# A change to a kernel

A Trainium2 kernel in Tile for eight cores. Each change is traced through the code before it is run; then its result is given, and at the end why.

## The inputs

From the reference program:

~~~python
kernel_name = 'mk_conv_seq_d2_conv_nchw256_44b6dc'
~~~

The reference program's inputs, by name, type and shape, before any split over the cores:

~~~text
x: bfloat16 [4, 256, 56, 56]
L0_conv_w_theta: bfloat16 [128, 256]
L0_conv_b_theta: bfloat16 [128]
L0_conv_w_phi: bfloat16 [128, 256]
L0_conv_b_phi: bfloat16 [128]
L0_conv_w_g: bfloat16 [128, 256]
L0_conv_b_g: bfloat16 [128]
L0_conv_w_rec: bfloat16 [256, 128]
L0_conv_b_rec: bfloat16 [256]
L0_conv_bn_gamma: bfloat16 [256]
L0_conv_bn_beta: bfloat16 [256]
L0_conv_bn_mean: bfloat16 [256]
L0_conv_bn_var: bfloat16 [256]
L1_conv_in_proj_w1: bfloat16 [1024, 256]
L1_conv_conv_w1: bfloat16 [512, 4]
L1_conv_conv_b1: bfloat16 [512]
L1_conv_x_proj_w1: bfloat16 [48, 512]
L1_conv_dt_proj_w1: bfloat16 [512, 16]
L1_conv_dt_proj_b1: bfloat16 [512]
L1_conv_A_log1: bfloat16 [512, 16]
L1_conv_D1: bfloat16 [512]
L1_conv_out_proj_w1: bfloat16 [256, 512]
L1_conv_in_proj_w2: bfloat16 [1024, 256]
L1_conv_conv_w2: bfloat16 [512, 4]
L1_conv_conv_b2: bfloat16 [512]
L1_conv_x_proj_w2: bfloat16 [48, 512]
L1_conv_dt_proj_w2: bfloat16 [512, 16]
L1_conv_dt_proj_b2: bfloat16 [512]
L1_conv_A_log2: bfloat16 [512, 16]
L1_conv_D2: bfloat16 [512]
L1_conv_out_proj_w2: bfloat16 [256, 512]
L1_conv_cat_conv_w: bfloat16 [256, 512]
L1_conv_cat_conv_b: bfloat16 [256]
~~~

## The kernel

This version passes the check below.

~~~python
import numpy as np
import concourse.bass as bass
import concourse.tile as tile
from concourse import mybir
from concourse.kernels import custom_comms
BF = mybir.dt.bfloat16
F16 = mybir.dt.float16
F32 = mybir.dt.float32
ALU = mybir.AluOpType
AF = mybir.ActivationFunctionType
AX = mybir.AxisListType
T = 14
CH = 392
N = 3136
def input_shard_spec():
    b = ("core_a", "core_b")
    return {
        "x": (b, None, None, None),
        "L0_conv_w_rec": ("hbm", None),
        "L0_conv_b_rec": ("hbm",),
        "L0_conv_bn_gamma": ("hbm",),
        "L0_conv_bn_beta": ("hbm",),
        "L0_conv_bn_mean": ("hbm",),
        "L0_conv_bn_var": ("hbm",),
        "L1_conv_cat_conv_w": ("hbm", None),
        "L1_conv_cat_conv_b": ("hbm",),
    }
def _tables():
    ident = np.eye(128, dtype=np.float32)
    p = np.arange(128)
    mc = np.zeros((128, 7), np.float32)
    for q in range(119):
        if q % 17 < 16:
            mc[q, q // 17] = 1.0
    ma = np.zeros((128, 7, 17), np.float32)
    for q in range(128):
        if q % 32 < 28:
            ma[q, (q % 32) % 7, :16] = -1.0
    wc = np.zeros((128, 119), np.float32)
    for q in range(119):
        if q % 17 < 16:
            wc[q, q] = 1.0
    return np.concatenate([ident, mc, ma.reshape(128, 119), wc], axis=1)
def kernel(tc, ins, outs):
    nc = tc.nc
    out = outs[0]
    L0 = {k[8:]: v for k, v in ins.items() if k.startswith("L0_conv_")}
    L1 = {k[8:]: v for k, v in ins.items() if k.startswith("L1_conv_")}
    def dram(name, shape):
        return nc.dram_tensor(name, list(shape), BF)
    zD = dram("zD", (128, N))
    YFP = dram("YFP", (2, 128, N))
    YG = dram("YG", (2, 2, 128, N))
    OD = dram("OD", (128, N))
    OG = dram("OG", (8, 128, N))
    UDm = [dram(f"UDm{i}", (2, 56, 7, 4, 256)) for i in range(2)]
    YDm = [dram(f"YDm{i}", (2, 56, 7, 4, 256)) for i in range(2)]
    DTP = [dram(f"DTP{k}", (4, 8, 4, 32, 4, 56)) for k in range(2)]
    with (
        tc.sbuf_pool(name="cst", bufs=1) as cst,
        tc.psum_pool(name="ph", bufs=1) as ph,
    ):
        tab_d = nc.inline_tensor(_tables())
        tab = cst.tile([128, 128 + 7 + 119 + 119], BF, name="tab")
        nc.gpsimd.dma_start(tab[:], tab_d[:])
        ident = tab[:, 0:128]
        maskC = tab[:, 128:135]
        maskA = tab[:, 135:254]
        wconst = tab[:, 254:373]
        hA = [ph.tile([128, 2, 512], F32, name=f"hA{k}") for k in range(2)]
        P0 = ph.tile([128, 2, 512], F32, name="P0")
        P1 = ph.tile([128, 2, 512], F32, name="P1")
        hh2 = [hA[k][:].rearrange("p a b -> p (a b)") for k in range(2)]
        ring = [P0, P1, hA[0], hA[1]]
        rn = [0]
        def work():
            rn[0] += 1
            return ring[rn[0] % 4]
        evac_n = [0]
        def evac(o, i):
            evac_n[0] += 1
            if evac_n[0] % 2:
                nc.scalar.copy(o, i)
            else:
                nc.vector.tensor_copy(o, i)
        main = tc.sbuf_pool(name="main", bufs=1)
        mw = main.__enter__()
        ones = mw.tile([1, CH], BF, name="ones392")
        nc.vector.memset(ones[:], 1.0)
        uT = cst.tile([128, 2, 59, 28], BF, name="uT")
        nc.vector.memset(uT[:, :, 0:3, :], 0.0)
        Rt = [mw.tile([128, 8, 224], BF, name=f"R{k}") for k in range(3)]
        Wb = [mw.tile([126, 7, 4, 119], BF, name=f"W{k}") for k in range(3)]
        mt = [[mw.tile([126, 2, 4, 256], BF, name=f"m{c}_{k}") for k in range(2)] for c in range(2)]
        nc.vector.memset(Rt[0][:], 0.0)
        for k in range(3):
            nc.gpsimd.memset(Wb[k][96:126], 0.0)
        for k in range(3):
            nc.vector.tensor_copy(Wb[k][0:119].rearrange("p t g c -> p (t g) c"),
                                  wconst[0:119].unsqueeze(1).to_broadcast((119, 28, 119)))
        WT = [None, None]
        def weights_load(i):
            n = str(i + 1)
            L = {}
            def wl():
                return mw.tile([128, 1024], BF, name="wl", tag="wl", bufs=3)
            L["wx"] = wl()[:].rearrange("p (b f) -> p b f", b=4)
            wsrc = L1["in_proj_w" + n].rearrange("(b p) f -> p b f", p=128)
            nc.scalar.dma_start(L["wx"], wsrc[:, 0:4])
            L["wz"] = wl()[:].rearrange("p (b f) -> p b f", b=4)
            nc.scalar.dma_start(L["wz"], wsrc[:, 4:8])
            L["wo"] = wl()[:].rearrange("p (b d) -> p b d", b=2)
            nc.scalar.dma_start(L["wo"], L1["out_proj_w" + n].rearrange("(b p) d -> p b d", p=128))
            L["xp"] = mw.tile([48, 512], BF, name="xp")
            nc.scalar.dma_start(L["xp"][:], L1["x_proj_w" + n][:, :])
            L["dtw"] = mw.tile([128, 4, 16], BF, name="dtw")
            nc.scalar.dma_start(L["dtw"][:], L1["dt_proj_w" + n].rearrange("(b p) r -> p b r", p=128))
            L["sm"] = sm = mw.tile([128, 4, 7], BF, name="sm")
            nc.gpsimd.dma_start(sm[:, :, 0:4], L1["conv_w" + n].rearrange("(b p) k -> p b k", p=128))
            nc.gpsimd.dma_start(sm[:, :, 6:7], L1["D" + n].rearrange("(b p) -> p b", p=128).unsqueeze(2))
            L["ar"] = ar = mw.tile([128, 32, 16], BF, name="ar")
            nc.gpsimd.memset(ar[:], 0.0)
            al = L1["A_log" + n].rearrange("(i r q) n -> r q i n", r=4, q=4)
            for r in range(4):
                for q in range(4):
                    p0 = 32 * r + q * 7
                    eng = nc.gpsimd
                    eng.dma_start(ar[p0:p0 + 7, :, :], al[r, q].unsqueeze(0).to_broadcast((7, 32, 16)))
            return L
        def weights_gen(i, L, tiles):
            W = {}
            WT[i] = W
            sm = L["sm"]
            W["cbr"] = mw.tile([1, 512], BF, name="cbr", tag="cbr", bufs=2)
            nc.gpsimd.dma_start(W["cbr"][:], L1["conv_b" + str(i + 1)][:].unsqueeze(0))
            smh = sm[:, :, 0:4]
            W["dD"] = mw.tile([128, 4, 128], BF, name="dD", tag="dD", bufs=2)
            WX = mw.tile([128, 2, 4, 512], BF, name="WX", tag="WX", bufs=1)
            WZ = mw.tile([128, 2, 512], BF, name="WZ", tag="WZ", bufs=1)
            W["X"], W["Z"] = WX, WZ
            ae = mw.tile([128, 32, 16], F32, name="ae")
            nc.scalar.activation(ae[:], L["ar"][:], AF.Exp)
            W["A"] = [None] * 4
            ve = nc.vector if i == 0 else nc.gpsimd
            def mkA(b):
                AS = mw.tile([128, 8, 119], BF, name="AS", tag="AS", bufs=5)
                ve.memset(AS[:], 0.0)
                ve.tensor_tensor(AS[:].rearrange("p d (s n) -> p d s n", n=17)[:, :, :, 0:16],
                                        ae[:, b * 8:b * 8 + 8, :].unsqueeze(2).to_broadcast((128, 8, 7, 16)),
                                        maskA.rearrange("p (s n) -> p s n", n=17)[:, :, 0:16].unsqueeze(1).to_broadcast((128, 8, 7, 16)),
                                        ALU.mult)
                W["A"][b] = AS
            W["mkA"] = mkA
            for b in range(4):
                dg = mw.tile([128, 4, 128], BF, name="dg", tag="dg", bufs=1)
                ve.tensor_tensor(dg[:], ident.unsqueeze(1).to_broadcast((128, 4, 128)),
                                        smh[:, b, :].unsqueeze(2).to_broadcast((128, 4, 128)), ALU.mult)
                for f in range(2):
                    ps = tiles()
                    nc.tensor.matmul(ps, L["wx"][:, b, f * 128:f * 128 + 128],
                                     dg[:].rearrange("p k d -> p (k d)"), start=True, stop=True)
                    evac(WX[:, f, :, b * 128:b * 128 + 128], ps.rearrange("p (k d) -> p k d", k=4))
                    yield
            for f in range(2):
                ps = tiles()
                for b in range(4):
                    nc.tensor.matmul(ps[:, b * 128:b * 128 + 128], L["wz"][:, b, f * 128:f * 128 + 128], ident, start=True, stop=True)
                evac(WZ[:, f, :], ps)
                yield
            ps = tiles()
            for b in range(4):
                nc.tensor.matmul(ps[:, b * 48:b * 48 + 48], L["xp"][:, b * 128:b * 128 + 128], tab[0:48, 0:48], start=True, stop=True)
            XP = mw.tile([128, 4, 48], BF, name="XP", tag="XP", bufs=1)
            evac(XP[:], ps[:, 0:192].rearrange("p (b c) -> p b c", b=4))
            yield
            ps = tiles()
            for b in range(4):
                nc.tensor.matmul(ps[0:16, b * 128:b * 128 + 128], L["dtw"][:, b, :], ident, start=True, stop=True)
            XC = mw.tile([128, 4, 119], BF, name="XC", tag="XC", bufs=1)
            nc.gpsimd.memset(XC[:], 0.0)
            for b in range(4):
                nc.gpsimd.tensor_copy(XC[:, b, :].rearrange("p (s n) -> p s n", n=17)[:, :, 0:16],
                                      XP[:, b, 32:48].unsqueeze(1).to_broadcast((128, 7, 16)))
            DT = mw.tile([17, 512], BF, name="DTW", tag="DTW", bufs=2)
            evac(DT[0:16, :], ps[0:16, :])
            nc.gpsimd.dma_start(DT[16:17, :], L1["dt_proj_b" + str(i + 1)][:].unsqueeze(0))
            W["P"], W["C"], W["DT"] = XP, XC, DT
            yield
            WO = mw.tile([128, 4, 256], BF, name="WO", tag="WO", bufs=2)
            W["O"] = WO
            for a in range(2):
                ps = tiles()
                for b in range(2):
                    for f in range(2):
                        nc.tensor.matmul(ps[:, b * 256 + f * 128:b * 256 + f * 128 + 128],
                                         L["wo"][:, f, (a * 2 + b) * 128:(a * 2 + b) * 128 + 128], ident, start=True, stop=True)
                evac(WO[:, a * 2:a * 2 + 2, :].rearrange("p b c -> p (b c)"), ps)
                yield
            for b in range(4):
                ve.tensor_tensor(W["dD"][:, b, :], ident, sm[:, b, 6:7].to_broadcast((128, 128)), ALU.mult)
        def weights(i):
            for _ in weights_gen(i, WL0, lambda: work()[:, 0, :]):
                pass
            for b in range(4):
                WT[i]["mkA"](b)
            return WT[i]
        WL0 = weights_load(0)
        with tc.sbuf_pool(name="l0", bufs=1) as l0:
            xin = ins["x"].rearrange("b c h w -> (b c) (h w)")
            xk = xin.rearrange("(k p) n -> p k n", p=128)
            xb = l0.tile([128, 2, N], BF, name="xb")
            for k in range(4):
                nc.sync.dma_start(xb[:, :, k * 784:(k + 1) * 784], xk[:, :, k * 784:(k + 1) * 784])
            for k in range(2):
                for b in range(4):
                    nc.sync.dma_start(DTP[k][b].rearrange("i r p q c -> (r p) i (q c)"), Rt[0][:])
            pid = nc.scalar.partition_id()
            xo = l0.tile([128, N], BF, name="xo")
            nc.scalar.dma_start(xo[:], xin[bass.ds((pid % 2) * 128, 128), :])
            wpg = l0.tile([128, 2, 256], BF, name="wpg")
            nc.scalar.dma_start(wpg[:, 0, :], L0["w_phi"][:, :])
            nc.scalar.dma_start(wpg[:, 1, :], L0["w_g"][:, :])
            wth = l0.tile([128, 256], BF, name="wth")
            nc.scalar.dma_start(wth[:], L0["w_theta"][:, :])
            wrec = l0.tile([128, 128], BF, name="wrec")
            nc.scalar.dma_start(wrec[:], L0["w_rec"][:, :])
            bpg = l0.tile([1, 256], BF, name="bpg")
            nc.scalar.dma_start(bpg[:, 0:128], L0["b_phi"][:].unsqueeze(0))
            nc.scalar.dma_start(bpg[:, 128:256], L0["b_g"][:].unsqueeze(0))
            vec = l0.tile([128, 6], BF, name="vec")
            for k, nm in enumerate(("bn_var", "bn_gamma", "bn_beta", "bn_mean", "b_rec", "b_theta")):
                nc.scalar.dma_start(vec[:, k:k + 1], L0[nm][:].unsqueeze(1))
            vf = l0.tile([128, 6], F32, name="vf")
            nc.vector.tensor_copy(vf[:], vec[:])
            sd = l0.tile([128, 4], F32, name="sd")
            nc.vector.tensor_scalar(sd[:, 0:1], vf[:, 0:1], 1e-5, None, ALU.add)
            nc.scalar.activation(sd[:, 1:2], sd[:, 0:1], AF.Sqrt)
            nc.vector.reciprocal(sd[:, 2:3], sd[:, 1:2])
            inv = l0.tile([128, 1], F32, name="inv")
            nc.vector.tensor_tensor(inv[:], sd[:, 2:3], vf[:, 1:2], ALU.mult)
            ps = work()
            for k in range(2):
                for w in range(2):
                    nc.tensor.matmul(ps[:, 0, k * 256 + w * 128:k * 256 + w * 128 + 128],
                                     wpg[:, w, k * 128:(k + 1) * 128], ident, start=True, stop=True)
            nc.tensor.matmul(ps[:, 1, 0:128], wrec[:], ident, start=True, stop=True)
            wpgT = l0.tile([128, 2, 256], BF, name="wpgT")
            nc.vector.tensor_copy(wpgT[:], ps[:, 0, :].rearrange("p (k c) -> p k c", k=2))
            wrecT = l0.tile([128, 128], BF, name="wrecT")
            nc.vector.tensor_copy(wrecT[:], ps[:, 1, 0:128])
            pg = l0.tile([112, 28, 256], BF, name="pg")
            for gr in range(7):
                ps = work()
                for b in range(4):
                    blk = gr * 4 + b
                    o = ps[0:112, b // 2, (b % 2) * 256:(b % 2) * 256 + 256]
                    for k in range(2):
                        nc.tensor.matmul(o, xb[:, k, blk * 112:blk * 112 + 112], wpgT[:, k, :],
                                         start=(k == 0), stop=False)
                    nc.tensor.matmul(o, ones[:, 0:112], bpg[:], start=False, stop=True)
                evac(pg[:, gr * 4:gr * 4 + 4, :].rearrange("p (a b) c -> p a (b c)", a=2), ps[0:112, :, :])
            sps = hA[0][:, 0, 0:128]
            for blk in range(28):
                nc.tensor.matmul(sps, pg[:, blk, 128:256], pg[:, blk, 0:128], start=(blk == 0), stop=(blk == 27))
            sT = l0.tile([128, 128], BF, name="sT")
            nc.scalar.mul(sT[:], sps, 1.0 / N)
            vps = hA[1][:, 0, 0:128]
            nc.tensor.matmul(vps, sT[:], wrecT[:], start=True, stop=True)
            V = l0.tile([128, 128], BF, name="V")
            nc.vector.tensor_copy(V[:], vps)
            ps = work()
            for k in range(2):
                nc.tensor.matmul(ps[:, 0, k * 128:(k + 1) * 128], wth[:, k * 128:(k + 1) * 128], V[:], start=True, stop=True)
            nc.tensor.matmul(ps[:, 1, 0:1], V[:], vec[:, 5:6], start=True, stop=True)
            PT = l0.tile([128, 2, 128], BF, name="PT")
            nc.vector.tensor_copy(PT[:], ps[:, 0, 0:256].rearrange("p (k c) -> p k c", k=2))
            qv = l0.tile([128, 4], F32, name="qv")
            nc.vector.tensor_tensor(qv[:, 0:1], ps[:, 1, 0:1], vf[:, 4:5], ALU.add)
            nc.vector.tensor_tensor(qv[:, 1:2], qv[:, 0:1], vf[:, 3:4], ALU.subtract)
            nc.vector.tensor_tensor(qv[:, 2:3], qv[:, 1:2], inv[:], ALU.mult)
            nc.vector.tensor_tensor(qv[:, 3:4], qv[:, 2:3], vf[:, 2:3], ALU.add)
            for c in range(4):
                ps = work()
                for b in range(2):
                    c0 = (c * 2 + b) * CH
                    for k in range(2):
                        nc.tensor.matmul(ps[:, b, 0:CH], PT[:, k, :], xb[:, k, c0:c0 + CH], start=(k == 0), stop=(k == 1))
                tmp = l0.tile([128, 2, CH], F32, name="tmp", tag="tmp", bufs=2)
                nc.scalar.activation(tmp[:], ps[:, :, 0:CH], AF.Identity, bias=qv[:, 3:4], scale=inv[:])
                zt = l0.tile([128, 2, CH], BF, name="zt", tag="zt", bufs=2)
                sl = slice(c * 2 * CH, (c + 1) * 2 * CH)
                nc.vector.tensor_tensor(zt[:], tmp[:], xo[:, sl].rearrange("p (a b) -> p a b", a=2), ALU.add)
                nc.sync.dma_start(zD[:, sl], zt[:].rearrange("p a b -> p (a b)"))
            WT[0] = weights(0)
            ztok = l0.tile([112, 14, 256], BF, name="ztok")
            nc.sync.dma_start(ztok[:], zD[:, :].flatten().rearrange("(a p f) -> p a f", p=112, f=256))
            for g0 in range(0, 14, 4):
                nb = min(4, 14 - g0)
                ps = work()
                for f in range(2):
                    for b in range(nb):
                        nc.tensor.matmul(ps[:, f, b * 112:b * 112 + 112], ztok[:, g0 + b, f * 128:f * 128 + 128],
                                         tab[0:112, 0:112], start=True, stop=True)
                for f in range(2):
                    evac(uT[:, f, 3:59, g0 * 2:(g0 + nb) * 2], ps[:, f, 0:nb * 112].rearrange("p (s t) -> p t s", t=56))
        units = [(i, c) for i in range(2) for c in range(4)]
        st = {}
        OFF = [0, 3, 7, 10]
        mn = tc.sbuf_pool(name="mn", bufs=1)
        mnp = mn
        mn = mnp.__enter__()
        dtr = mn.tile([17, CH], BF, name="dtr", tag="dtr", bufs=1)
        nc.vector.memset(dtr[:], 1.0)
        pw2 = [P0, P1]
        pn = [0]
        def wtile():
            pn[0] += 1
            return pw2[pn[0] % 2]
        def ptile():
            return wtile()[:, 0, :]
        def prep(u):
            i, c = units[u]
            W = WT[i]
            d = st[u] = {}
            xs = mn.tile([128, 4, CH], BF, name="xs", tag="xs", bufs=1)
            zs = mn.tile([128, 4, CH], BF, name="zs", tag="zs", bufs=1)
            XSD = dram(f"XSD{u}", (2, 128, 4, CH))
            d["XSD"] = XSD
            win = lambda o: uT[:, :, c * T + o:c * T + o + T, :]
            for hh in range(2):
                pt = wtile()
                for k in range(2):
                    b = hh * 2 + k
                    nc.tensor.matmul(pt[:, k, 0:CH], W["cbr"][:, b * 128:b * 128 + 128], ones[:], start=True, stop=False)
                    for f in range(2):
                        for tap in range(4):
                            nc.tensor.matmul(pt[:, k, 0:CH], W["X"][:, f, tap, b * 128:b * 128 + 128],
                                             win(tap)[:, f].rearrange("p t s -> p (t s)"),
                                             start=False, stop=(f == 1 and tap == 3))
                        yield
                nc.scalar.activation(xs[:, hh * 2:hh * 2 + 2, :], pt[:, :, 0:CH], AF.Silu)
            for hh in range(2):
                pt = wtile()
                for k in range(2):
                    b = hh * 2 + k
                    for f in range(2):
                        nc.tensor.matmul(pt[:, k, 0:CH], W["Z"][:, f, b * 128:b * 128 + 128],
                                         win(3)[:, f].rearrange("p t s -> p (t s)"),
                                         start=(f == 0), stop=(f == 1))
                nc.scalar.activation(zs[:, hh * 2:hh * 2 + 2, :], pt[:, :, 0:CH], AF.Silu)
                yield
            nc.gpsimd.dma_start(XSD[0], xs[:])
            nc.gpsimd.dma_start(XSD[1], zs[:])
            pt = wtile()
            for b in range(4):
                nc.tensor.matmul(pt[0:16, 0, 0:CH], W["P"][:, b, 0:16], xs[:, b, :], start=(b == 0), stop=(b == 3))
            nc.vector.tensor_copy(dtr[0:16, :], pt[0:16, 0, 0:CH])
            for b in range(4):
                nc.tensor.matmul(pt[0:119, 1, 0:CH], W["C"][:, b, :], xs[:, b, :], start=(b == 0), stop=(b == 3))
            cr = mn.tile([119, CH], BF, name="cr", tag="cr", bufs=1)
            nc.vector.tensor_copy(cr[:], pt[0:119, 1, 0:CH])
            d["cr"] = cr
            yield
            dt = mn.tile([128, 4, 7, 4, T], BF, name="dt", tag="e3", bufs=2)
            for hh in range(2):
                pt = wtile()
                for k in range(2):
                    b = hh * 2 + k
                    nc.tensor.matmul(pt[:, k, 0:CH], W["DT"][:, b * 128:b * 128 + 128], dtr[:], start=True, stop=True)
                for k in range(2):
                    nc.scalar.activation(dt[:, hh * 2 + k].rearrange("p s g t -> p t (s g)"),
                                         pt[:, k, 0:CH].rearrange("p (t k) -> p t k", t=T), AF.Softplus)
            yield
            D = DTP[u % 2]
            uu = mn.tile([128, 4, T, 28], BF, name="uu", tag="e3", bufs=2)
            for b in range(4):
                for q in range(4):
                    (nc.sync if q == 0 else nc.gpsimd).dma_start(
                        D[b].rearrange("i r p q c -> (i r) p q c")[:, q * 7:q * 7 + 7, q, :],
                        dt[q:128:4, b].rearrange("p s g t -> p s (g t)"))
                nc.gpsimd.tensor_tensor(uu[:, b], dt[:, b].rearrange("p s g t -> p t (s g)"),
                                        xs[:, b, :].rearrange("p (t k) -> p t k", t=T), ALU.mult)
            pt = wtile()
            for blk in range(4):
                for b in range(4):
                    nc.tensor.matmul(pt[0:98, 0, blk * 32:blk * 32 + 32], xs[:, b, blk * 98:blk * 98 + 98],
                                     W["P"][:, b, 16:48], start=(b == 0), stop=(b == 3))
            bcf = mn.tile([98, 4, 32], F32, name="bcf", tag="bcf", bufs=1)
            nc.vector.tensor_copy(bcf[:], pt[0:98, 0, 0:128].rearrange("p (a b) -> p a b", a=4))
            bct = mn.tile([98, 4, 17], BF, name="bct", tag="bct", bufs=1)
            prod = mn.tile([98, 4, 16], F32, name="prod", tag="prod", bufs=1)
            cbs = mn.tile([98, 4, 1], F32, name="cbs", tag="cbs", bufs=1)
            nc.gpsimd.tensor_copy(bct[:, :, 0:16], bcf[:, :, 0:16])
            nc.gpsimd.tensor_tensor(prod[:], bcf[:, :, 0:16], bcf[:, :, 16:32], ALU.mult)
            nc.vector.tensor_reduce(cbs[:], prod[:], AX.X, ALU.add)
            nc.gpsimd.tensor_copy(bct[:, :, 16:17], cbs[:])
            BCD = dram(f"BCD{u}", (CH, 17))
            nc.sync.dma_start(BCD.rearrange("(b p) n -> p b n", p=98), bct[:])
            d["BCD"] = BCD
            yield
            ut = mn.tile([98, 4, 512], BF, name="ut", tag="tk", bufs=1)
            uf = uu[:].rearrange("p b t k -> p b (t k)")
            for hh in range(2):
                pt = wtile()
                for k in range(2):
                    blk = hh * 2 + k
                    for b in range(4):
                        nc.tensor.matmul(pt[0:98, k, b * 128:b * 128 + 128], uf[:, b, blk * 98:blk * 98 + 98], ident, start=True, stop=True)
                nc.scalar.copy(ut[:, hh * 2:hh * 2 + 2, :], pt[0:98])
                yield
            for k in range(2):
                nc.gpsimd.dma_start(UDm[i][k].rearrange("t s g e -> (t s g) e")[c * CH:(c + 1) * CH].rearrange("(b p) e -> p b e", p=98),
                                    ut[:, :, k * 256:k * 256 + 256])
            d["UD"] = True
        def wbuild(H):
            u, hf = H // 2, H % 2
            d = st[u]
            Wt = Wb[H % 3]
            o = Wt[0:119].rearrange("p t g (s n) -> p t g s n", n=17)
            crv = d["cr"][:].rearrange("p (t s g) -> p t g s", s=7, g=4)[:, hf * 7:hf * 7 + 7]
            for g in range(4):
                nc.gpsimd.tensor_tensor(o[:, :, g, :, 16], crv[:, :, g, :],
                                        maskC[0:119].unsqueeze(1).to_broadcast((119, 7, 7)), ALU.mult)
            src = d["BCD"].rearrange("(t s g) n -> s t g n", s=7, g=4)
            for s in range(7):
                (nc.sync if s % 2 else nc.gpsimd).dma_start(Wt[119 + s:120 + s, :, :, s * 17:s * 17 + 17], src[s:s + 1, hf * 7:hf * 7 + 7])
        def rload(u, b):
            R = Rt[(u * 4 + b) % 3]
            st[u]["R", b] = R
            nc.gpsimd.dma_start(R[:], DTP[u % 2][b].rearrange("i r p q c -> (r p) i (q c)"))
        jn = [0]
        def job(u, dh, J):
            i, c = units[u]
            d = st[u]
            b = dh * 2 + J // 8
            jp, rp = (J % 8) // 2, J % 2
            AS = WT[i]["A"][b]
            if J == 0:
                d["a", dh] = mn.tile([119, 16, 4, 224], F16, name="a", tag="a", bufs=3)
            a = d["a", dh]
            R = d["R", b]
            pt = wtile()
            for sl in range(2):
                for rh in range(2):
                    r = rp * 2 + rh
                    il = jp * 2 + sl
                    nc.tensor.matmul(pt[0:119, rh, sl * 224:sl * 224 + 224].rearrange("p (g q t) -> p q g t", g=4, q=4),
                                     AS[32 * r:32 * r + 28, il, :],
                                     R[32 * r:32 * r + 28, il, :].rearrange("p (q g t) -> p q g t", q=4, g=4),
                                     start=True, stop=True)
            i0 = (J // 8) * 8 + jp * 2
            nc.scalar.activation(a[:, i0:i0 + 2, rp * 2:rp * 2 + 2, :].rearrange("p s r x -> p r s x"),
                                 pt[0:119, :, 0:448].rearrange("p r (s x) -> p r s x", s=2), AF.Exp)
        def mtile(i, c, p):
            return mt[c][(p + i) % 2]
        def uin(i, c, p):
            g0, g1 = max(2 * p - 1, 0), min(2 * p + 1, 56)
            s0 = g0 - (2 * p - 1)
            m = mtile(i, c, p)
            nc.sync.dma_start(m[119:126, s0:s0 + g1 - g0].rearrange("p t g e -> p t (g e)"),
                              UDm[i][c, g0:g1].rearrange("t s g e -> s t (g e)"))
        def yout(i, c, p):
            m = mtile(i, c, p)
            nc.sync.dma_start(YDm[i][c, 2 * p - 2:2 * p].rearrange("t s g e -> s t (g e)"),
                              m[16:119:17].rearrange("p t g e -> p t (g e)"))
        def step(c, k):
            i, gt = k // 56, k % 56
            hc = hh2[c]
            if k and gt == 0:
                m2 = mtile(i - 1, c, 28)[:, 1]
                nc.vector.tensor_copy(m2[0:119], hc[0:119, :].rearrange("p (g e) -> p g e", g=4))
                yout(i - 1, c, 28)
            if k == 112:
                return
            p, sl = (gt + 1) // 2, (gt + 1) % 2
            m = mtile(i, c, p)[:, sl]
            if gt == 0:
                nc.gpsimd.memset(m[0:119], 0.0)
                uin(i, c, 0)
                uin(i, c, 1)
            else:
                a = st[k // T]["a", c]
                av = a[:].rearrange("p i r (g q t) -> p g (i r) q t", g=4, q=4)[:, :, :, :, k % T]
                nc.vector.tensor_tensor(m[0:119].rearrange("p g (J d) -> p g J d", d=4),
                                        hc[0:119, :].rearrange("p (g J d) -> p g J d", g=4, d=4), av, ALU.mult)
                if sl == 1:
                    yout(i, c, p)
                elif gt < 55:
                    uin(i, c, p + 1)
            for g in range(4):
                nc.tensor.matmul(hc[0:119, g * 256:g * 256 + 256], Wb[(k // 7) % 3][:, k % 7, g, :], m[:, g, :],
                                 start=True, stop=True)
        def post(u):
            i, c = units[u]
            d = st[u]
            W = WT[i]
            yt = mn.tile([98, 4, 512], BF, name="yt", tag="tk", bufs=1)
            for k in range(2):
                nc.gpsimd.dma_start(yt[:, :, k * 256:k * 256 + 256],
                                    YDm[i][k].rearrange("t s g e -> (t s g) e")[c * CH:(c + 1) * CH].rearrange("(b p) e -> p b e", p=98))
            rl = [mn.tile([128, 4, CH], BF, name="rl", tag="rl", bufs=2) for _ in range(2)]
            for k in range(2):
                nc.gpsimd.dma_start(rl[k][:], d["XSD"][k])
            yg = mn.tile([128, 4, CH], BF, name="yg", tag="e3", bufs=2)
            yield
            yield
            for hh in range(2):
                pt = wtile()
                for k in range(2):
                    b = hh * 2 + k
                    nc.tensor.matmul(pt[:, k, 0:CH], W["dD"][:, b, :], rl[0][:, b, :], start=True, stop=False)
                    for blk in range(4):
                        nc.tensor.matmul(pt[:, k, blk * 98:blk * 98 + 98], yt[:, blk, b * 128:b * 128 + 128],
                                         tab[0:98, 0:98], start=False, stop=(blk == 3))
                nc.vector.tensor_tensor(yg[:, hh * 2:hh * 2 + 2, :], pt[:, :, 0:CH], rl[1][:, hh * 2:hh * 2 + 2, :], ALU.mult)
                yield
            yo = mn.tile([112, 4, 256], BF, name="yo", tag="yo", bufs=1)
            pt = wtile()
            for blk in range(4):
                n = 56 if blk == 3 else 112
                for b in range(4):
                    nc.tensor.matmul(pt[0:n, blk // 2, (blk % 2) * 256:(blk % 2) * 256 + 256], yg[:, b, blk * 112:blk * 112 + n],
                                     W["O"][:, b, :], start=(b == 0), stop=(b == 3))
                if blk == 1:
                    yield
            nc.scalar.copy(yo[:, 0:2, :].rearrange("p a c -> p (a c)"), pt[0:112, 0, :])
            nc.scalar.copy(yo[:, 2, :], pt[0:112, 1, 0:256])
            nc.scalar.copy(yo[0:56, 3, :], pt[0:56, 1, 256:512])
            dst = YFP[i].flatten().rearrange("(s t f) -> t s f", t=56, f=256)
            for blk in range(4):
                n = 2 if blk == 3 else 4
                nc.gpsimd.dma_start(dst[c * T + blk * 4:c * T + blk * 4 + n], yo[0:n * 28, blk, :])
        def wstream():
            L = weights_load(1)
            for _ in range(3):
                yield
            for _ in weights_gen(1, L, ptile):
                yield
        class Stream:
            def __init__(self):
                self.q = []
            def pull(self, n=1):
                while self.q and n > 0:
                    try:
                        next(self.q[0])
                        n -= 1
                    except StopIteration:
                        self.q.pop(0)
            def drain(self):
                while self.q:
                    self.pull()
        S = Stream()
        S.q.append(prep(0))
        S.drain()
        wbuild(0)
        for b in range(3):
            rload(0, b)
        pend = [(0, 0, J) for J in range(16)]
        def jobrun(n):
            for _ in range(n):
                if pend:
                    jb = pend.pop(0)
                    b = jb[1] * 2 + jb[2] // 8
                    if jb[0] == 4 and jb[2] % 8 == 0:
                        WT[1]["mkA"](b)
                    job(*jb)
        jobrun(16)
        OFF = [0, 10]
        for K in range(8 * T + 1 + OFF[1]):
            u, rel = K // T, K % T
            if u < 8:
                if rel == 0:
                    if u < 7:
                        S.q.append(prep(u + 1))
                    if u == 2:
                        S.q.append(wstream())
                    if u >= 2:
                        S.q.append(post(u - 2))
                if rel == 1:
                    rload(u, 3)
                if rel == 4:
                    wbuild(2 * u + 1)
                if rel == 5:
                    S.drain()
                    pend += [(u, 1, J) for J in range(16)]
                if rel == 9:
                    if u < 7:
                        rload(u + 1, 0)
                        rload(u + 1, 1)
                if rel == 10:
                    jobrun(16)
                    if u < 7:
                        pend += [(u + 1, 0, J) for J in range(16)]
                if rel == 11 and u < 7:
                    wbuild(2 * u + 2)
                if rel == 13 and u < 7:
                    rload(u + 1, 2)
            if K == 8 * T:
                S.q.append(post(6))
            for c in range(2):
                k = K - OFF[c]
                if 0 <= k <= 8 * T:
                    step(c, k)
                if S.q:
                    S.pull(2)
                else:
                    jobrun(2)
            if rel == 13:
                jobrun(16)
        S.drain()
        S.q.append(post(7))
        S.drain()
        mnp.__exit__(None, None, None)
        main.__exit__(None, None, None)
        pairs = [[0, 1], [2, 3], [4, 5], [6, 7]]
        custom_comms.collective(tc, "AllGather", ALU.bypass, pairs, [YFP[:, :, :]], [YG[:, :, :, :]])
        with tc.sbuf_pool(name="fin", bufs=1) as fin:
            cw = fin.tile([128, 512], BF, name="cw")
            nc.scalar.dma_start(cw[:], L1["cat_conv_w"][:, :])
            cbb = fin.tile([128, 1], BF, name="cbb")
            nc.scalar.dma_start(cbb[:], L1["cat_conv_b"][:].unsqueeze(1))
            cbf = fin.tile([128, 1], F32, name="cbf")
            nc.vector.tensor_copy(cbf[:], cbb[:])
            ps = work()
            for k in range(4):
                nc.tensor.matmul(ps[:, 0, k * 128:k * 128 + 128], cw[:, k * 128:k * 128 + 128], ident, start=True, stop=True)
            CT = fin.tile([128, 4, 128], BF, name="CT")
            nc.vector.tensor_copy(CT[:], ps[:, 0, :].rearrange("p (k o) -> p k o", k=4))
            zz = fin.tile([128, N], BF, name="zz")
            nc.sync.dma_start(zz[:], zD[:, :])
            ye = fin.tile([128, 2, 2, N], BF, name="ye")
            for hf in range(2):
                for i in range(2):
                    nc.sync.dma_start(ye[:, hf, i, :], YG[hf, i])
            ob = fin.tile([128, N], BF, name="ob")
            for c in range(4):
                ps = work()
                for b in range(2):
                    c0 = (c * 2 + b) * CH
                    for k in range(4):
                        nc.tensor.matmul(ps[:, b, 0:CH], CT[:, k, :], ye[:, k % 2, k // 2, c0:c0 + CH], start=(k == 0), stop=(k == 3))
                sl = slice(c * 2 * CH, (c + 1) * 2 * CH)
                nc.vector.scalar_tensor_tensor(ob[:, sl].rearrange("p (a b) -> p a b", a=2), ps[:, :, 0:CH], cbf[:],
                                               zz[:, sl].rearrange("p (a b) -> p a b", a=2), ALU.add, ALU.add)
            nc.sync.dma_start(OD[:, :], ob[:])
        custom_comms.collective(tc, "AllGather", ALU.bypass, [list(range(8))], [OD[:, :]], [OG[:, :, :]])
        nc.sync.dma_start(out.rearrange("b c h w -> (b c h w)").rearrange("(p n) -> p n", p=128),
                          OG[:, :, :].flatten().rearrange("(p n) -> p n", p=128))
~~~

## The check

Each version is built for the chip and then run in the instruction-level simulator with its race detector on. The run must end, and the outputs must be finite and agree with the reference within bounds. A version can fail by a data race, a semaphore race, a deadlock, NaN or inf, wrong values, a read of memory that it has not written, or a refusal by the build. The simulator fills memory that was never written with NaN and refuses most reads of bytes that still belong to an earlier tile. Tile gives a tile its slot at its first write; tiles of one tag take their slots in the order in which the code first writes them, while other ready work may be reordered; a deadlock over slots is found when the kernel is built. The race detector takes semaphore waits and drains, with what follows from them, as order. Queue order serves between TensorE's matmuls and transposes, except in the row-tile case below; on another engine it does not order a compute instruction's write after an earlier compute instruction's read, whatever the distance. It also counts as data races, when nothing orders them, two engines on one PSUM bank and 32-partition quadrant, reads included; two matmuls from different row tiles of one tiling mode into one bank and quadrant; and two Pool instructions in which different Q7 cores both read or both write the same 16 partitions, the cores being counted from each operand's start partition. A wait on an engine's compute instruction covers its earlier compute instructions. Most reads of SBUF or PSUM bytes last written under another tensor's name are refused, padding included.

## Change 1, to the kernel above

~~~diff
--- before.py
+++ after.py
@@ -375,7 +375,7 @@
             uu = mn.tile([128, 4, T, 28], BF, name="uu", tag="e3", bufs=2)
             for b in range(4):
                 for q in range(4):
-                    (nc.sync if q == 0 else nc.gpsimd).dma_start(
+                    (nc.sync if q % 2 == 0 else nc.gpsimd).dma_start(
                         D[b].rearrange("i r p q c -> (i r) p q c")[:, q * 7:q * 7 + 7, q, :],
                         dt[q:128:4, b].rearrange("p s g t -> p s (g t)"))
                 nc.gpsimd.tensor_tensor(uu[:, b], dt[:, b].rearrange("p s g t -> p t (s g)"),
@@ -397,7 +397,7 @@
             BCD = dram(f"BCD{u}", (CH, 17))
             nc.sync.dma_start(BCD.rearrange("(b p) n -> p b n", p=98), bct[:])
             d["BCD"] = BCD
-            yield
+            yield "burst"
             ut = mn.tile([98, 4, 512], BF, name="ut", tag="tk", bufs=1)
             uf = uu[:].rearrange("p b t k -> p b (t k)")
             for hh in range(2):
@@ -539,10 +539,13 @@
         class Stream:
             def __init__(self):
                 self.q = []
+                self.burst = False
             def pull(self, n=1):
                 while self.q and n > 0:
                     try:
-                        next(self.q[0])
+                        if next(self.q[0]) == "burst":
+                            self.burst = False
+                            return
                         n -= 1
                     except StopIteration:
                         self.q.pop(0)
@@ -572,25 +575,31 @@
                 if rel == 0:
                     if u < 7:
                         S.q.append(prep(u + 1))
+                        S.burst = True
                     if u == 2:
                         S.q.append(wstream())
-                    if u >= 2:
-                        S.q.append(post(u - 2))
+                    pend += [(u, 1, J) for J in range(16)]
+                if rel == 2 and u >= 2:
+                    pg_ = post(u - 2)
+                    next(pg_)
+                    S.q.append(pg_)
                 if rel == 1:
                     rload(u, 3)
                 if rel == 4:
                     wbuild(2 * u + 1)
-                if rel == 5:
-                    S.drain()
-                    pend += [(u, 1, J) for J in range(16)]
                 if rel == 9:
                     if u < 7:
+                        while S.burst:
+                            S.pull()
                         rload(u + 1, 0)
                         rload(u + 1, 1)
                 if rel == 10:
                     jobrun(16)
                     if u < 7:
                         pend += [(u + 1, 0, J) for J in range(16)]
+                if rel == 10:
+                    while u < 7 and "UD" not in st[u + 1]:
+                        S.pull()
                 if rel == 11 and u < 7:
                     wbuild(2 * u + 2)
                 if rel == 13 and u < 7:
@@ -601,10 +610,12 @@
                 k = K - OFF[c]
                 if 0 <= k <= 8 * T:
                     step(c, k)
-                if S.q:
+                if S.burst:
                     S.pull(2)
                 else:
                     jobrun(2)
+                    if rel >= 7 or u >= 8:
+                        S.pull(1)
             if rel == 13:
                 jobrun(16)
         S.drain()
~~~

### Trace

1. The hunks, in order.
 - `dt` store to `DTP`: q=2 moves from the Pool queue to the SP queue. Same bytes; DRAM `DTP[u%2]`, tile `dt` (tag e3).
 - `yield` after the `BCD` store becomes `yield "burst"`; the `ut` part (tag `tk`, bufs=1) comes after it.
 - `Stream` gets `burst`; `pull` clears it and returns on "burst".
 - rel 0: sets `S.burst`, appends the dh=1 jobs (tag `a`, bufs=3); `post(u-2)` no longer appended here.
 - rel 2: `post(u-2)` is created, advanced once with `next(pg_)`, then appended. Touches `yt` (tag `tk`), `rl` (bufs=2).
 - rel 5: `S.drain()` and the job append go away.
 - rel 9: pulls until `burst` is False before `rload(u+1, 0)`.
 - rel 10: pulls until `"UD"` is in `st[u+1]`.
 - Inner loop: `pull(2)` while burst, else `jobrun(2)` and, from rel 7, `pull(1)`. P0/P1 through `wtile()`.

2. The q=2 store. It reads `dt[2:128:4, b]` and writes `[:, 14:21, 2, :]` of `DTP`. It is a plain DMA without cast (BF to BF), legal on SP. `rload` reads `DTP` under the same tensor name; Tile tracks that dependency whatever queue issues it. Closed.

3. Yield count of `prep`. The X part yields inside `for f`: 2·2·2 = 8. Z gives 2, `cr` 1, `dt` 1, so 12 plain yields and the thirteenth is "burst". The inner loop pulls 2 per c, 4 per K: rel 0 ends at 4, rel 1 at 8, rel 2 at 12, and rel 3 c=0 reaches "burst". `BCD`, `d["cr"]` and the `DTP` stores are emitted by then, so `rload(u+1, 0)` at rel 9 comes after its writers. Then rel 7 c=0 and c=1 take the two `ut` yields, and rel 8 c=0 finishes `prep` and sets `d["UD"]`.

4. Are the early dh=1 jobs short of `R`? J 0..7 use b=2, loaded at rel 13 of the unit before (unit 0: before the loop). J 8..15 use b=3, loaded at rel 1. With u<7 no job runs until rel 3. With u=7 burst is False, so rel 0 runs J 0..3 (b=2) only, and `rload(7, 3)` precedes J 4 onwards. Each key exists.

5. Tag `a`, three slots. First writes go a(0,0) s0, a(0,1) s1, a(1,0) s2, a(1,1) s0, a(2,0) s1. a(1,1) is written from K=17, after the last read of a(0,0) at K=13. a(2,0) is written from K=24; a(0,1) is last read by `step(1, 13)` at K=23. `jobrun(16)` at rel 10 completes a(u,1) before `step(1, 14u)`, and the one at rel 13 completes a(u+1,0). This closes.

6. `cr` has bufs=1, and `prep(u+1)` writes it at rel 2, while `wbuild(2u+1)` reads the old one at rel 4. Is that a cycle? The Pool reads in `wbuild` need the old `cr`, `BCD{u}` and the `Wb` buffer freed by earlier steps; none needs P0/P1 or the new `cr`. The scheduler may run them ahead of the waiting write. The base kernel has the same times here (4 pulls per K), and the dependency graph is acyclic.

7. Now `tk`, bufs=1, shared by `ut` in `prep` and `yt` in `post`. Before the change `prep(u+1)` was ahead of `post(u-2)` in the queue, so `ut` was written, stored to `UDm`, and only then `yt` was written. Trace u=2 after the change, starting with the queue. u=0 and u=1 append no post; `prep(1)` and `prep(2)` finish at rel 8, so the queue is empty at K=28. At rel 0 it becomes `[prep(3), wstream]`. At rel 2, `next(pg_)` on `post(0)` runs these lines up to its first `yield`:
 `nc.gpsimd.dma_start(yt[:, :, k * 256:k * 256 + 256], ...)`.
 That is the first write of `yt`(0) in tag `tk`. `post(0)` is then appended: `[prep(3), wstream, post(0)]`.

8. `ut`(3) is first written at rel 7 by `nc.scalar.copy(ut[:, hh * 2:hh * 2 + 2, :], pt[0:98])`. Tiles of one tag are first written in code order, so `yt`(0) holds the sole slot, and this copy waits for its release. The release needs all readers of `yt`(0): the matmuls `nc.tensor.matmul(pt[:, k, blk * 98:blk * 98 + 98], yt[:, blk, b * 128:b * 128 + 128], ...)` in `post(0)`. In code order those come after the whole of `prep(3)` and of `wstream`.

9. Could the scheduler simply move those matmuls ahead of the copy, as in step 6? Their `pt` is `wtile()`, that is P0 or P1, single fixed tiles with no spare slot. The two `ut` copies (hh=0 and hh=1) read one of P0/P1 each, both banks, partitions 0..97. The `post(0)` matmuls write both banks of P0 and of P1, all 128 partitions, later in code order. The write-after-read on the same PSUM bytes makes them wait for the `ut` copies. So: the `ut`(3) copy waits for the slot of `yt`(0); that slot waits for the `post(0)` matmuls; those wait for the `ut`(3) copy to have read P0 or P1. This is a real cycle.

10. Is there any way round it? `yt`(0) cannot take its slot later: its DMA is emitted at rel 2, five trips before the copy. Its own inputs are ready: `YDm` tokens 0..391 of the second half are stored by K=24, and `ut`(2) is released once its `UDm` stores end. Swapping the first writes is excluded by the order within a tag. The DMA for `yt` needs nothing from `ut`(3). No schedule escapes.

11. Remaining places. `yg` is allocated at rel 2 but first written in the hh loop, after `dt` and `uu` of `prep(3)`, so its e3 order is harmless. `wstream` (17 yields) is FIFO-ahead of `prep(4)`, so `WT[1]` is full when `prep(4)` reads it, at u=3 rel 2. The `while S.burst` loop ends because the prep is always in the queue. `st[u+1]` exists at rel 10, since rel 9 forced "burst".

12. Weighing. The `DTP` queue, `a` slots, `R` keys and weights order close. The early `next(pg_)` reverses the order of `yt` and `ut` in a one-slot tag, while the readers of `yt` stay behind the `ut` copies through P0/P1. The cycle first appears at u=2 with `yt`(0) and `ut`(3), is independent of timing, and should be found over slots while the kernel is built: a deadlock.

Verdict before the run: it deadlocks (chance of passing: 3 in 100).

### Result

The version deadlocked.

~~~text
concourse.bass_interp.DeadlockException: Deadlock detected!
Tile AS_2837 (needed by I-2838, InstMemset from kernel.py::147) is waiting for a slot of tag 'AS' (without tag= or offset=, a tile's tag is its name) of pool 'main' (bufs=5); all of that tag's slots are held by AS_2743, AS_462, AS_465, AS_468, AS_471.
Tile dg_2127 (needed by I-2128, InstTensorTensor from kernel.py::156) is waiting for a slot of tag 'dg' (without tag= or offset=, a tile's tag is its name) of pool 'main' (bufs=1); all of that tag's slots are held by dg_2088.
Tile rl_2347 (needed by I-2349, InstDMACopy from kernel.py::503) is waiting for a slot of tag 'rl' (without tag= or offset=, a tile's tag is its name) of pool 'mn' (bufs=2); all of that tag's slots are held by rl_1754, rl_1755.
Tile ut_1997 (needed by I-2006, InstTensorCopy from kernel.py::409) is waiting for a slot of tag 'tk' of pool 'mn' (bufs=1); all of that tag's slots are held by yt_1751.
If the tiles on a line above must be live at the same time, raise bufs= for their tag or give some of them another tag.
Core 0, ins I-2028, InstDMACopy from kernel.py::412 deadlocked waiting for instruction I-2021, InstTensorCopy from kernel.py::409 to complete in instruction I-2028
Core 0, ins I-2028, InstDMACopy from kernel.py::412 deadlocked waiting for instruction I-2006, InstTensorCopy from kernel.py::409 to complete in instruction I-2028
Core 0, ins I-2090, InstMatmult from kernel.py::160 deadlocked waiting for instruction I-2006, InstTensorCopy from kernel.py::409 to complete in instruction I-2090
Core 0, ins I-2091, InstTensorCopy from kernel.py::85 deadlocked waiting for instruction I-2090, InstMatmult from kernel.py::160 to complete in instruction I-2091
Core 0, ins I-2091, InstTensorCopy from kernel.py::85 deadlocked waiting for instruction I-2006, InstTensorCopy from kernel.py::409 to complete in instruction I-2091
[cut]
~~~

## Trying a fix

Steps 7 to 10 found this fault: `ut_1997`, needed by I-2006, waits in one-slot tag `tk` for `yt_1751`. The `dg_2127`, `rl_2347` and `AS_2837` lines likely follow from it; the message is cut. The early `next(pg_)` must come after `UD`, without another slot.

~~~diff
--- before.py
+++ after.py
@@ -580,8 +580,4 @@
                         S.q.append(wstream())
                     pend += [(u, 1, J) for J in range(16)]
-                if rel == 2 and u >= 2:
-                    pg_ = post(u - 2)
-                    next(pg_)
-                    S.q.append(pg_)
                 if rel == 1:
                     rload(u, 3)
@@ -601,4 +597,8 @@
                     while u < 7 and "UD" not in st[u + 1]:
                         S.pull()
+                    if u >= 2:
+                        pg_ = post(u - 2)
+                        next(pg_)
+                        S.q.append(pg_)
                 if rel == 11 and u < 7:
                     wbuild(2 * u + 2)
~~~

At rel 10 every reader of `ut`(u+1) is already emitted, and `post(u-2)` precedes `prep(u+2)` in the queue, so `tk` closes. `post(0)` ends behind `wstream` by u=3 rel 2; `post(1)` to `post(5)` have eight pulls from rel 10 for four remaining yields, so `rl` closes too. `prep(4)` reaches burst at u=3 rel 5, and eight b=2 jobs precede the rel 9 reload. No space is added. A hidden slot or PSUM cycle is the remaining risk. Chance of passing: 85 in 100.

The patched version gave wrong values.

~~~text
AssertionError: relative error 1.057104e+08 > 2e-2
assert 105710387.8602756 < 0.02
~~~

### A second try, on top of the first

The run shows the slot deadlock gone; the error of 1.057104e+08 is a fault it hid. `post` takes `pt = wtile()`, writes blocks 0 and 1 into bank 0, and stops at `if blk == 1: yield`; only afterwards does `yo` read that bank. The change's `jobrun(2)` followed by `pull(1)` lets jobs run at that stop, and each of two consecutive jobs takes one of P0 and P1. Their matmuls with `start=True` overwrite the held bank, so `yo` likely copies exponents instead of the projection. The kernel before the change ran no queued jobs there. `prep` holds `pt` over its X yields too, but in the loop runs them only while `S.burst` bars jobs; its `ut` part and `weights_gen` evacuate before yielding. A repair must keep jobs out between write and read, so that one yield goes.

~~~diff
--- before.py
+++ after.py
@@ -522,6 +522,4 @@
                     nc.tensor.matmul(pt[0:n, blk // 2, (blk % 2) * 256:(blk % 2) * 256 + 256], yg[:, b, blk * 112:blk * 112 + n],
                                      W["O"][:, b, :], start=(b == 0), stop=(b == 3))
-                if blk == 1:
-                    yield
             nc.scalar.copy(yo[:, 0:2, :].rearrange("p a c -> p (a c)"), pt[0:112, 0, :])
             nc.scalar.copy(yo[:, 2, :], pt[0:112, 1, 0:256])
~~~

All four projection blocks and their `yo` copies now lie in one segment, so program order makes any later job wait for those reads. Each post has one yield fewer after its early advance, three instead of four, so it ends sooner and the queue order stays; `prep(4)` still bursts at u=3 rel 5. No tile or slot is added. The risk is another fault behind the wrong values, since the message names no line. Chance of passing: 90 in 100.

The patched version passed the check.

The run confirms the two tries together; only the first ran alone, and the patched version was not run on a chip. The patch cures both faults. It gives up the loads at rel 2, now at rel 10, and one yield in `post`. "must come after `UD`" is too strong even with one slot: to break this cycle, the advance need only come after the first write of `ut`. A separate tag for `yt`, which adds a slot, would also break it, but its 4,096 bytes a partition do not fit beside the other pools. "after its early advance" is false for `post(6)` and `post(7)`, which get none.

## Why change 1 failed

Two rules decide the case. Tiles of one tag are first written in code order, so a tile in a one-slot tag may not be written ahead of another writer that its own readers stand behind. The passing kernel queued `prep(u + 1)` ahead of `post(u - 2)` and advanced no post early.

A single fixed tile such as P0 or P1 is not protected by its name. Tile orders accesses as the code emits them, so another writer emitted while a generator is stopped between its matmuls and their read replaces the data, without a deadlock or a race. In the passing kernel the inner loop ran jobs only with `S.q` empty, and `S.drain()` at rel 5 emptied it before the `jobrun(16)` calls of rel 10 and rel 13. The change dropped that drain. By the counts for the first try's version, `post(1)` to `post(4)` stop there with jobs pending; `post(0)` passes the place during a burst, and `post(5)` with no job left.

On a chip. The build stops while the instructions are being ordered, so no program exists and nothing reaches a chip.

The trace in hindsight. Steps 7 to 9 decided the deadlock, and step 10 closed the ways out.

Step 3 is false as a general count: "rel 3 c=0 reaches "burst"" holds for u=0 to 6 except u=3. At u=3 the queue starts with the last 5 wstream yields and 4 of `post(0)` (3 in the patched version), so `prep(4)` starts at rel 2, c=0 and reaches "burst" at rel 5, c=0. The verdict, at u=2, does not depend on it.

Step 6 is right that `cr` makes no cycle, but its "writes it at rel 2" fails at u=3 for the same reason as step 3: there the write comes at rel 4. The base kernel writes the new `cr` at rel 2 in every unit that has a next one, ahead of the reads in `wbuild(2 * u + 1)` at rel 4. So does the patched version except at u=3, where the write comes at rel 4, after `wbuild(7)`; both pass.

Step 1 notes that the inner loop now mixes jobs and pulls over P0/P1, but no later step asks which generator holds a `wtile()` across a `yield`. Steps 11 and 12 leave that place out, and the first try's run showed it.

To carry over. When a generator is advanced early, list the first tile writes that the advance emits and check each tag whose slots they can fill: if the readers that would free a slot must themselves wait for a later writer of that tag, here through shared PSUM tiles, the slot order closes a cycle. When other work is newly mixed between pulls, check each `yield` for a shared tile that is written before it and read after it.
